# Gated cross-attention layers with feed-forward blocks and low-bit weight quantization

A Trainium2 kernel in Tile, and a series of changes to it. Each change is traced through the code, then its result is given.

The kernel keeps `s.x` on chip and runs attention and feed-forward layers over it, with most matmuls done as three products of high and low parts by `mm3`. `l0x` walks 64 units and `l1x` 32, and each loop prepares scores, softmax parts and weight splits a few units ahead in slots that `Ring` objects hand out. Beside them `L3W` quantizes 34 weight blocks into `s.w3` and `s.d3`: a block enters `s.fpa` at slot 18 or 22, is rounded with scratch at 24, and leaves from slot 26 or 27 through `w3.store()`. `l0x` runs 26 of these jobs, split at a `yield` over two units, and `l1x` runs the other 8. Tile orders overlapping accesses as the code issues them, so a slot holds what the last issued writer put there.

## The inputs

The reference program's inputs, by name, type and shape:

~~~text
x: float32 [2, 256, 512]
ctx_4096: float32 [2, 512, 512]
g_xattn: float32 [4]
g_ffn: float32 [4]
L0_xattn_Wq: float32 [512, 4096]
L0_xattn_Wk: float32 [512, 512]
L0_xattn_Wv: float32 [512, 512]
L0_xattn_Wo: float32 [4096, 512]
L0_ffn_W_org: float32 [512, 512]
L0_ffn_lora_down: float32 [8, 512, 64]
L0_ffn_lora_up: float32 [8, 64, 512]
L0_ffn_lora_keys: float32 [8, 128]
L0_ffn_Wq: float32 [128, 512]
L1_xattn_Wq: float32 [1536, 512]
L1_xattn_Wk: float32 [384, 512]
L1_xattn_Wv: float32 [384, 512]
L1_xattn_Wo: float32 [512, 1536]
L1_ffn_route_w: float32 [8, 512]
L1_ffn_A: float32 [8, 16, 512]
L1_ffn_Bw: float32 [8, 512, 16]
L2_xattn_Wq: float32 [512, 512]
L2_xattn_Wk: float32 [512, 128]
L2_xattn_Wv: float32 [512, 128]
L2_xattn_Wo: float32 [512, 512]
L2_ffn_gate_w: float32 [1376, 512]
L2_ffn_up_w: float32 [1376, 512]
L2_ffn_down_w: float32 [512, 1376]
L2_ffn_gate_a: float32 [16, 512]
L2_ffn_gate_b: float32 [1376, 16]
L2_ffn_up_a: float32 [16, 512]
L2_ffn_up_b: float32 [1376, 16]
L2_ffn_down_a: float32 [16, 1376]
L2_ffn_down_b: float32 [512, 16]
L3_xattn_x1_scale: float32 [1]
L3_xattn_x1_zp: float32 [1]
L3_xattn_x2_scale: float32 [1]
L3_xattn_x2_zp: float32 [1]
L3_ffn_w_gate: float32 [1376, 512]
L3_ffn_w_up: float32 [1376, 512]
L3_ffn_w_down: float32 [512, 1376]
~~~

## The kernel

This version passes the check below. Parts that the changes do not touch are left out, as marked.

~~~python
from contextlib import ExitStack
import concourse.bass as bass
import concourse.tile as tile
from concourse import mybir
from concourse.masks import make_identity
from concourse._compat import with_exitstack
FP = mybir.dt.float32
FR = mybir.dt.float32r
BF = mybir.dt.bfloat16
F16 = mybir.dt.float16
F8 = mybir.dt.float8e4
I32 = mybir.dt.int32
AF = mybir.ActivationFunctionType
ALU = mybir.AluOpType
AX = mybir.AxisListType
PSUM = bass.MemoryType.PSUM
DRAM = bass.MemoryType.DRAM
T = 512
D = 512
KC = 4
EPS = 1e-5
MAGIC = 12582912.0
KB = 256
FRA = 100
FRB = 20
HB = 48
FPA = 28
NH = 1376
ORDER = ("tensor","vector","scalar","gpsimd","sync")
HC = [(i * 128, min(128, NH - i * 128)) for i in range(11)]
class State:
    pass
def f(ap):
    return ap.bitcast(FP) if ap.dtype == FR else ap
def shaped(ap, dims):
    if len(dims) == 1:
        return ap
    if len(dims) == 2:
        return ap.rearrange("p (a b) -> p a b", b=dims[1])
    return ap.rearrange("p (a b c) -> p a b c", b=dims[1], c=dims[2])
def prod(dims):
    n = 1
    for d in dims:
        n *= d
    return n
class Mem:
    def __init__(self, s):
        self.s = s
    def fr(self, kb, *dims, p=128):
        n, o = prod(dims), int(kb * KB)
        if kb < FRA:
            assert o + n <= FRA * KB
            t = self.s.fra
        else:
            o -= FRA * KB
            assert o + n <= FRB * KB
            t = self.s.frb
        return shaped(t[:p, o:o + n], dims)
    def fp(self, kb, *dims, p=128, dt=FP):
        n, o = prod(dims), int(kb * KB)
        if dt == BF:
            t, o = self.s.fpa.bitcast(BF), 2 * o
        else:
            t = self.s.fpa if dt == FP else self.s.fpa.bitcast(dt)
        return shaped(t[:p, o:o + n], dims)
    def h16(self, kb, *dims, p=128):
        o = int(kb * 512)
        assert o + prod(dims) <= HB * 512
        return shaped(self.s.half[:p, o:o + prod(dims)], dims)
    def hl(self, kb, *dims, p=128):
        n = prod(dims) / KB
        return [self.fr(kb, *dims, p=p), self.fr(kb + n, *dims, p=p)]
class Ring:
    def __init__(self, offs):
        self.offs, self.i = list(offs), 0
    def next(self):
        o = self.offs[self.i % len(self.offs)]
        self.i += 1
        return o
def split(nc, raw, hi, lo, hi_eng="act", lo_eng="dve"):
    if hi_eng == "act":
        ins = nc.scalar.copy(hi, raw)
    elif hi_eng == "dve":
        ins = nc.vector.tensor_copy(hi, raw)
    else:
        ins = nc.gpsimd.tensor_scalar(hi, raw, 1.0, 1.0, ALU.mult, ALU.mult)
    if lo_eng == "dve":
        nc.vector.tensor_sub(lo, raw, f(hi))
    else:
        nc.gpsimd.tensor_sub(lo, raw, f(hi))
    return ins
def evac(nc, ps, hi, lo, scale=1.0):
    nc.scalar.activation(hi, ps, AF.Copy, scale=scale)
    if isinstance(scale, float) and scale == 1.0:
        nc.vector.tensor_sub(lo, ps, f(hi))
    else:
        nc.vector.scalar_tensor_tensor(lo, ps, scale, f(hi), ALU.mult, ALU.subtract)
def mm3(nc, ps, a, b, start, stop):
    nc.tensor.matmul(ps, a[0], b[0], start=start, stop=False)
    nc.tensor.matmul(ps, a[0], b[1], start=False, stop=False)
    return nc.tensor.matmul(ps, a[1], b[0], start=False, stop=stop)
def after(s, ins, dma):
    if dma is None:
        return
    info = mybir.DependencyInfo(mybir.DependencyClass.NoSync, mybir.DependencyReason.SCHED_ONLY)
    s.tc.add_manual_dep(ins.ins, dma.ins.name, info, reason="bank held until the load lands")
class InOrder:
    def __init__(self, s, engine):
        self.s, self.engine, self.on, self.last = s, engine, False, None
# ... lines 110 to 118 left out
    def __init__(self, s, nc):
        self.nc = nc
        self.tensor, self.vector, self.scalar, self.gpsimd, self.sync = (
            InOrder(s, e) for e in (nc.tensor, nc.vector, nc.scalar, nc.gpsimd, nc.sync))
    def order(self, *names):
        for n in ("tensor", "vector", "scalar", "gpsimd", "sync"):
            e = getattr(self, n)
            e.on, e.last = n in names, None
def pm(s, name, *dims, dt=FP):
    return s.pm.tile([128] + list(dims), dt, tag="m", name=name)
def small(s, tag, n=1, group="w"):
    w = 8 if n <= 8 else 16
    bufs = {"w8": 28, "w16": 8, "q16": 6}[f"{group}{w}"]
    return s.small.tile([128, w], FP, tag=f"{group}{w}", name=tag, bufs=bufs)[:, :n]
def load_split(s, dram, hi, lo, hi_eng="act", lo_eng="dve", ring=None, behind=None):
    raw = s.m.fp((ring or s.raw).next(), *hi.shape[1:], p=hi.shape[0])
    s.nc.sync.dma_start(raw, dram)
    after(s, split(s.nc, raw, hi, lo, hi_eng, lo_eng), behind)
# ... lines 137 to 151 left out
def layernorm(s, tb, outs):
    m, rs = ln_rs(s, tb, len(outs))
    for t, out in enumerate(outs):
        s.nc.vector.tensor_scalar(out, s.x[:, tb + t, :], m[:, t:t + 1], rs[:, t:t + 1], ALU.subtract, ALU.mult)
def ln_stats(s, b, slots=None):
    s.xns[b] = [s.m.fp(o, D) for o in slots or (s.xn.next(), s.xn.next())]
    layernorm(s, 2 * b, s.xns[b])
def ln_t(s, b, sums=None):
    nc = s.nc
    for t, xn in enumerate(s.xns.pop(b)):
# ... lines 162 to 172 left out
def add_x(s, tb, ps, g):
    with s.tc.high_priority(offset=200):
        s.nc.vector.scalar_tensor_tensor(s.x[:, tb, :], ps, g, s.x[:, tb, :], ALU.mult, ALU.add)
def setup(ctx, tc, x_d, gx_d, gf_d, ctxT_d, ctx_d):
# ... lines 177 to 180 left out
    const = ctx.enter_context(tc.tile_pool(name="const", bufs=1))
    s.const = const
    s.small = ctx.enter_context(tc.tile_pool(name="small", bufs=4))
    s.dram = ctx.enter_context(tc.tile_pool(name="scratch", bufs=1, space=DRAM))
    s.pm = ctx.enter_context(tc.tile_pool(name="pm", bufs=4, space=PSUM))
    s.psS = ctx.enter_context(tc.tile_pool(name="psS", bufs=2, space=PSUM))
    s.x = const.tile([128, 4, D], FP, name="x")
    s.fra = const.tile([128, FRA * KB], FR, name="fra")
    s.fpa = const.tile([128, FPA * KB], FP, name="fpa")
    s.frb_pool = tc.tile_pool(name="frb", bufs=1)
    pool = s.frb_pool.__enter__()
    s.frb = pool.tile([128, FRB * KB], FR, name="frb")
    s.half = pool.tile([128, HB * 512], F16, name="half")
# ... lines 194 to 198 left out
    s.ident = const.tile([128, 128], FP, name="ident")
    make_identity(nc, s.ident)
    nc = s.nc
    s.cmax2, s.cmax, s.hmax = (const.tile([128] + d, FP, name=f"cmax{i}") for i, d in enumerate(([2, KC], [KC], [KC])))
    s.identb = const.tile([128, 128], BF, name="identb")
    nc.vector.tensor_copy(s.identb, s.ident)
    s.nhalf = const.tile([128, 2], FP, name="nhalf")
    nc.gpsimd.memset(s.nhalf, -0.5)
    g = const.tile([128, 8], FP, name="g")
    s.g = const.tile([128, 8], FP, name="gt")
    s.gx_d, s.gf_d, s.graw = gx_d, gf_d, g
    return s
def load_gains(s):
    nc = s.nc
    nc.sync.dma_start(s.graw[:, 0:4], s.gx_d.unsqueeze(0).to_broadcast([128, 4]))
    nc.sync.dma_start(s.graw[:, 4:8], s.gf_d.unsqueeze(0).to_broadcast([128, 4]))
    nc.scalar.activation(s.g, s.graw, AF.Tanh)
def load_x(s):
    for b in range(2):
        s.nc.sync.dma_start(s.x[:, 2 * b:2 * b + 2, :], s.x_d[b].rearrange("(t p) d -> p t d", p=128))
class Half:
    def __init__(self, s):
        self.s = s
        self.sv, self.out = (s.const.tile([128, 1], FP, name=f"hs{i}") for i in range(2))
# ... lines 223 to 235 left out
def amax(s, out, src):
    s.nc.vector.tensor_reduce(out, f(src), AX.X, ALU.max, apply_absolute_value=True)
class Attn:
    def __init__(self, s, HD, kT, v, ering, pring, eTring):
        self.s, self.HD, self.kT, self.v = s, HD, kT, v
        self.e, self.p, self.eT = ering, pring, eTring
        self.sps, self.es, self.ss, self.ps, self.eTs = {}, {}, {}, {}, {}
    def scores(self, q, g, key, b, qb):
        s, nc = self.s, self.s.nc
        sps = s.psS.tile([128, 1024], FP, tag="S", name="S")
# ... lines 246 to 250 left out
    def exps(self, key, qb):
# ... lines 252 to 259 left out
        self.es[key, qb] = e
    def sums(self, key):
        s, nc = self.s, self.s.nc
        rs = small(s, "rs", 2)
        nc.vector.reciprocal(rs, self.ss[key])
        nc.vector.tensor_scalar(rs, rs, 2.0 ** 14, None, ALU.mult)
        self.ss[key] = rs
    def parts(self, key):
        s, nc = self.s, self.s.nc
        rs = self.ss.pop(key)
        p = self.ps[key] = s.m.h16(self.p.next(), 4, 768)
        for qb in range(2):
            e, hi, lo = self.es.pop((key, qb)), p[:, qb, :], p[:, 2 + qb, :]
            nc.scalar.activation(hi, e, AF.Copy, scale=rs[:, qb:qb + 1])
            nc.vector.scalar_tensor_tensor(lo, e, rs[:, qb:qb + 1], hi, ALU.mult, ALU.subtract)
    def turn(self, key):
        t = self.eTs[key] = self.s.m.h16(self.eT.next(), 24, 128)
        self.s.nc.sync.dma_start_transpose(t, self.ps.pop(key).rearrange("p a k -> p (a k)"))
    def values(self, g, key, b):
        s, nc = self.s, self.s.nc
        ps = pm(s, "avp", 512)
        eT = self.eTs.pop(key).rearrange("p (i q c) k -> p i q c k", i=2, q=2)
        out = ps[:self.HD, :256].rearrange("p (q k) -> p q k", q=2)
        for c in range(6):
            tb = 4 * b + c if c < 4 else 8 + 2 * b + c - 4
            mm3(nc, out, [self.v(g, i, tb) for i in range(2)], [eT[:, i, :, c, :] for i in range(2)], c == 0, c == 5)
        return ps
def l0x(s, nxt_layer, w3, wq_d, wk_d, wv_d, wo_d):
# ... lines 288 to 296 left out
    def ks(nb, kc):
        if nb < 2:
            return [cT[nb][i][:, kc, :] for i in range(2)]
        return [s.xT[i][:, kc, :] for i in range(2)]
    def kproj(nb):
        ps = [pm(s, "kps", 512) for _ in range(4)]
        order = [(kc, g) for kc in range(KC) for g in range(4)]
        for kc, g in order if nb == 0 else sorted(order, key=lambda z: z[1]):
            mm3(nc, ps[g], [w[:, kc, g * 128:(g + 1) * 128] for w in wk], ks(nb, kc), kc == 0, kc == KC - 1)
            if kc == KC - 1:
                evac(nc, ps[g], *[kTb[g][i][:, nb * 512:(nb + 1) * 512] for i in range(2)])
    for kc in range(KC):
        load_split(s, wk_d[:, kc, :], wk[0][:, kc, :], wk[1][:, kc, :], ring=pr)
# ... lines 310 to 331 left out
    nc.vector.tensor_scalar(s.hmax, s.cmax, 23.0, None, ALU.max)
    half.set(s.hmax, wmax)
    def vproj(tb):
        ps = pm(s, "vps", 4, 128)
        for kc in range(KC):
            a = [t[:, (tb % 4) * 128:(tb % 4 + 1) * 128] for t in ks(tb // 4, kc)]
            mm3(nc, ps.rearrange("p a b -> p (a b)"), a, [w[:, kc % 2, :] for w in (wv01, wv23)[kc // 2]],
                kc == 0, kc == KC - 1)
        evac(nc, ps.rearrange("p a b -> p (a b)"), vb[0][:, tb, :], vb[1][:, tb, :], half.sv)
    wqr, wor, qr = Ring([84, 76]), Ring([96, 64, 100, 104]), Ring([72, 80, 68])
    orr = Ring([88, 90, 92, 94])
    at = Attn(s, 128, lambda g, i: kTb[g][i], lambda g, i, tb: vb[i][:, tb, g * 128:(g + 1) * 128],
              Ring([0, 3, 6, 9]), Ring([24, 30]), Ring([36, 42]))
    q, qps, wq, wo, oT, raws, rawr = {}, {}, {}, {}, {}, {}, Ring([12, 14, 16, 20])
    scale = 1.0 / 128.0 ** 0.5
    wq_d = wq_d.rearrange("h p a b -> h p (a b)")
    def emit_load(name, d, h):
        raws[name, h] = m.fp(rawr.next(), 512)
        nc.sync.dma_start(raws[name, h], d[h])
    def emit_split_w(name, h):
        if name == "q":
            t = wq[h] = m.hl(wqr.next(), KC, 128)
            dst = [z.rearrange("p a b -> p (a b)") for z in t]
        else:
            dst = wo[h] = m.hl(wor.next(), D)
        split(nc, raws.pop((name, h)), *dst, lo_eng="pool")
    def emit_q(h, part=None):
        if part != 1:
            qps[h] = pm(s, "qps", 512)
        for kc in range(KC) if part is None else range(2 * part, 2 * part + 2):
            mm3(nc, qps[h], [w[:, kc, :] for w in wq[h]], [t[:, kc, :] for t in s.xT], kc == 0, kc == KC - 1)
        if part == 0:
            return
        q[h] = m.hl(qr.next(), T)
        if part is None:
            evac_q(h)
    def evac_q(h):
        evac(nc, qps.pop(h), q[h][0], q[h][1], scale)
    def emit_wo(hp, b, qb):
        ps = pm(s, "wops", 512)
        for j in range(2):
            mm3(nc, ps, [o[:, qb * 128:(qb + 1) * 128] for o in oT[2 * hp + j, b]], wo[2 * hp + j], j == 0, j == 1)
        add_x(s, 2 * b + qb, ps, gain)
    units = [(2 * hp + j, b) for hp in range(16) for b in range(2) for j in range(2)]
    def emit_s(u):
        if u < len(units):
            h, b = units[u]
            for qb in range(2):
                at.scores(q[h], h // 8, (h, b), b, qb)
    def emit_e(u):
        if u < len(units):
            for qb in range(2):
                at.exps(units[u], qb)
    def emit_split_of(n):
        hp, k = n // 4, n % 4
        name, h = (("o", 2 * hp + 1), ("q", 2 * hp + 5), ("o", 2 * hp + 2), ("q", 2 * hp + 6))[k]
        return (name, h) if h < 32 else None
    emit_load("q", wq_d, 0)
    emit_load("q", wq_d, 1)
    emit_load("o", wo_d, 0)
    for tb in range(8):
        vproj(tb)
    emit_split_w("q", 0)
    emit_q(0)
    emit_load("q", wq_d, 2)
    emit_s(0)
    emit_e(0)
    emit_split_w("q", 1)
    emit_q(1)
    emit_s(1)
    at.sums(units[0])
    at.parts(units[0])
    at.turn(units[0])
    emit_e(1)
    for tb in range(8, 12):
        vproj(tb)
    emit_s(2)
    emit_split_w("o", 0)
    emit_load("q", wq_d, 3)
    at.sums(units[1])
    at.parts(units[1])
    at.turn(units[1])
    emit_e(2)
    emit_split_w("q", 2)
    emit_q(2)
    at.sums(units[2])
    at.parts(units[2])
    emit_split_w("q", 3)
    emit_load("q", wq_d, 4)
    emit_load("o", wo_d, 1)
    emit_q(3)
    emit_split_w("q", 4)
    emit_load("q", wq_d, 5)
    early = nxt_layer.load(Ring([22, 24, 26]))
    job = None
    nc.order(*ORDER)
    for u, (h, b) in enumerate(units):
        hp, k = u // 4, u % 4
        if u % 2 and u > 3:
            w3.store()
        if u % 2 and 0 < u < 52:
            w3.load(u // 2)
        w = emit_split_of(u + 2)
        if w:
            emit_load(w[0], wq_d if w[0] == "q" else wo_d, w[1])
        ps = at.values(h // 8, (h, b), b)
        if u + 2 < len(units):
            at.turn(units[u + 2])
        emit_s(u + 3)
        oT[h, b] = m.hl(orr.next(), 256)
        evac(nc, ps[:, :256], oT[h, b][0], oT[h, b][1], half.out)
        emit_e(u + 3)
        if 2 <= u < 54:
            if u % 2 == 0:
                job = w3.step(False)
                next(job)
            else:
                list(job)
        if u >= 56:
            next(early, None)
            if u >= 59:
                next(early, None)
        more = u + 3 < len(units)
        if more:
            at.sums(units[u + 3])
        if k >= 2:
            emit_wo(hp, 0, k - 2)
        elif hp > 0:
            emit_wo(hp - 1, 1, k)
        part = (1, 0, 1, 0)[k]
        h2 = 2 * hp + (3, 4, 4, 5)[k]
        if 3 < h2 < 32:
            emit_q(h2, part)
        if more:
            at.parts(units[u + 3])
        if part and 3 < h2 < 32:
            evac_q(h2)
        w = emit_split_of(u)
        if w:
            emit_split_w(*w)
    ln_stats(s, 0)
    nc.order()
    nxt_layer.load_keys()
    nxt_layer.ln(0)
    for qb in range(2):
        emit_wo(15, 1, qb)
    ln_stats(s, 1)
def selector(nc, t, width):
    n = t.shape[1]
    nc.gpsimd.memset(t, 1.0)
    nc.gpsimd.affine_select(out=t, in_=t, compare_op=ALU.is_ge, fill=0.0, base=0,
                            pattern=[[1, n]], channel_multiplier=-width)
    nc.gpsimd.affine_select(out=t, in_=t, compare_op=ALU.is_ge, fill=0.0, base=width - 1,
                            pattern=[[-1, n]], channel_multiplier=width)
class L0F:
    def __init__(self, s, worg_d, ld_d, lu_d, keys_d, wq_d):
        self.s, self.d = s, (worg_d, ld_d, lu_d, keys_d, wq_d)
        self.sums, self.ops, self.q, self.e, self.cf, self.hT = {}, {}, {}, {}, {}, {}
    def load(self, ring):
        s, nc, m = self.s, self.s.nc, self.s.m
        self.worg, self.ld = ([[t[:, kc, :] for t in m.hl(o, KC, D)] for kc in range(KC)] for o in (16, 32))
        self.lu = [[m.fr(108 + 2 * kc, D), m.fr((116, 118, 64, 66)[kc], D)] for kc in range(KC)]
        for w, d in zip((self.worg, self.ld, self.lu), self.d):
            for kc in range(KC):
                load_split(s, d[:, kc, :], w[kc][0], w[kc][1], lo_eng="dve" if kc % 2 else "pool", ring=ring)
                yield
    def load_keys(self):
        s, nc, m = self.s, self.s.nc, self.s.m
        self.wq, self.sel, self.keys = m.fp(0, KC, 128), m.fp(3, 512, p=8), m.fp(6, 8)
        nc.sync.dma_start(self.wq, self.d[4])
        nc.sync.dma_start(self.keys, self.d[3])
        selector(nc, self.sel, 64)
    def xT(self, b):
        return [t[:, :, b * 256:(b + 1) * 256] for t in self.s.xT]
    def ln(self, b):
        self.sums[b] = small(self.s, "sums", 2 * KC)
        ln_t(self.s, b, self.sums[b])
    def base(self, b, t):
        s = self.s
        if t == 0:
            self.ops[b] = s.psS.tile([128, 2, 512], FP, tag="S", name="ops0f")
# ... lines 513 to 515 left out
    def query(self, b):
        s, nc = self.s, self.s.nc
        mean = small(s, "mean", KC)
        nc.vector.tensor_add(mean, self.sums[b][:, 0:KC], self.sums[b][:, KC:2 * KC])
        ps = pm(s, "qps0f", 512)
        for kc in range(KC):
            nc.tensor.matmul(ps[:, 0:1], self.wq[:, kc, :], mean[:, kc:kc + 1], start=kc == 0, stop=kc == KC - 1)
        self.q[b] = small(s, "q0f")
        nc.vector.tensor_scalar(self.q[b], ps[:, 0:1], 1.0 / 256.0, 1.0 / 128.0 ** 0.5, ALU.mult, ALU.mult)
    def scores(self, b):
        s, nc = self.s, self.s.nc
        ps = pm(s, "sps0f", 512)
        nc.tensor.matmul(ps[0:1, 0:8], self.q[b], self.keys, start=True, stop=True)
        nm, ss, rs = (small(s, t)[:1] for t in ("nm0f", "ss0f", "rs0f"))
        e = self.e[b] = small(s, "e0f", 8)[:1]
# ... lines 531 to 534 left out
    def coef(self, b):
        s, nc = self.s, self.s.nc
        tps = pm(s, "tps0f", 512)
        nc.tensor.transpose(tps[0:8, 0:1], self.e[b], s.ident[0:1, 0:1])
        eT = small(s, "eT0f")[:8]
        nc.vector.tensor_copy(eT, tps[0:8, 0:1])
        self.e[b] = eT
    def spread(self, b):
        s, nc = self.s, self.s.nc
        cps = pm(s, "cps0f", 512)
        for c in range(4):
            nc.tensor.matmul(cps[:, c:c + 1], self.sel[:, c * 128:(c + 1) * 128], self.e[b], start=c == 0, stop=c == 3,
                             skip_group_check=True)
        self.cf[b] = small(s, "coef", 4)
# ... lines 549 to 556 left out
    def h_evac(self, b, c, ps):
        s = self.s
        if b not in self.hT:
            self.hT[b] = [s.m.fr(o, 4, 256) for o in ((48, 52), (56, 60))[b]]
        hT = self.hT[b]
        evac(s.nc, ps[:, :256], hT[0][:, c, :], hT[1][:, c, :], self.cf[b][:, c:c + 1])
# ... lines 563 to 583 left out
def l1x(s, l2_kv, w3, l1, wq_d, wk_d, wv_d, wo_d):
# ... lines 585 to 592 left out
    def spread(ps, i, n, dst, scale=1.0):
        evac(nc, ps[0:96, 0:n], *[dst(i, j)[0:96] for j in range(2)], scale)
        evac(nc, ps[96:128, 0:n], *[dst(3, j)[32 * i:32 * i + 32] for j in range(2)], scale)
# ... lines 596 to 601 left out
    def vproj(src, tb):
        ps = pm(s, "vps1", 512)
        for kc in range(KC):
            mm3(nc, ps[:, :384], src(kc), [w[:, kc, :] for w in wv], kc == 0, kc == KC - 1)
        evac(nc, ps[:, :384], vb[0][:, tb, :], vb[1][:, tb, :], half.sv)
    def csrc(h, a, n):
        return lambda kc: [cT[h][i][:, kc, a:a + n] for i in range(2)]
    def xsrc(a, n):
        return lambda kc: [t[:, kc, a:a + n] for t in s.xT]
# ... lines 611 to 635 left out
    def emit_load(name, d, qd, i):
        raws[name, qd, i] = m.fp(rawr.next(), 512)
        nc.sync.dma_start(raws[name, qd, i], d[qd, i])
    def emit_split(name, qd, i, dst):
        split(nc, raws.pop((name, qd, i)), *dst, lo_eng="pool")
    def emit_q(qd, i):
        wq = m.hl(wqr.next(), 512)
        emit_split("q", qd, i, wq)
        ps = pm(s, "qps1", 512)
        for kc in range(KC):
            mm3(nc, ps, [w[:, kc * 128:(kc + 1) * 128] for w in wq], [t[:, kc, :] for t in s.xT], kc == 0, kc == KC - 1)
        for h in (4 * qd + i, 4 * qd + 3):
            if h not in q:
                q[h] = m.hl(qr.next(), T, p=96)
        spread(ps, i, 512, lambda g, j: q[4 * qd + g][j], scale)
    def emit_wo_split(qd, i):
        wo[qd, i] = m.hl(wor.next(), D)
        emit_split("o", qd, i, wo[qd, i])
    def emit_wo(qd, tb):
        ps = pm(s, "wops1", 512)
        b, qb = tb // 2, tb % 2
        for i in range(3):
            mm3(nc, ps, [o[:, qb * 128:(qb + 1) * 128] for o in oT[qd, b, i][1]], wo[qd, i], i == 0, i == 2)
            if qb == 1:
                ofree.append(oT[qd, b, i][0])
        add_x(s, tb, ps, gain)
    units = [(h, b) for h in range(12) for b in range(2)] + [(h, b) for b in range(2) for h in range(12, 16)]
    def emit_s(u):
        if u < len(units):
            h, b = units[u]
            for qb in range(2):
                at.scores(q[h], h // 4, (h, b), b, qb)
            for qb in range(2):
                at.exps((h, b), qb)
    for i in range(3):
        emit_load("q", wq_d, 0, i)
    emit_q(0, 0)
    emit_s(0)
    emit_s(1)
    for tb in range(12):
        vproj(csrc(tb // 4, tb % 4 * 128, 128) if tb < 8 else xsrc((tb - 8) * 128, 128), tb)
        if tb == 3:
            at.sums(units[0])
            at.parts(units[0])
            at.turn(units[0])
        elif tb == 7:
            emit_q(0, 1)
            emit_s(2)
            at.sums(units[1])
            at.parts(units[1])
            at.turn(units[1])
    emit_q(0, 2)
    for u, (h, b) in enumerate(units):
        qd, k = u // 8, u % 8
        ps = at.values(h // 4, (h, b), b)
        if u + 2 < len(units):
            at.sums(units[u + 2])
            at.parts(units[u + 2])
            at.turn(units[u + 2])
        i = h % 4
        if i < 3:
            kb = ofree.pop(0)
            oT[qd, b, i] = (kb, m.hl(kb, 256))
            evac(nc, ps[0:96, :256], *[o[0:96] for o in oT[qd, b, i][1]], half.out[0:96])
        else:
            for i in range(3):
                evac(nc, ps[32 * i:32 * i + 32, :256], *[o[96:128] for o in oT[qd, b, i][1]],
                     half.out[32 * i:32 * i + 32])
        if qd < 3:
            if k in (1, 3, 5):
# ... lines 706 to 708 left out
        if k in (2, 4, 5):
            emit_load("o", wo_d, qd, k // 2 - 1 if k < 5 else 2)
        emit_s(u + 3)
        if k in (4, 6, 7):
            emit_wo_split(qd, k // 2 - 2 if k < 7 else 2)
        if k < 2 and qd > 0:
            emit_wo(qd - 1, k + 2)
        if qd < 3 and k == 7:
            emit_wo(qd, 0)
            emit_wo(qd, 1)
        if 17 <= u < 21:
            l2_kv.load_q(u - 17)
        if u == 22:
            l2_kv.load_w()
        if qd == 3:
            if k == 0:
                l1.load()
                l2_kv.load(0)
            elif k == 3:
                l2_kv.k(0)
            elif k == 4:
                l2_kv.v(0)
            elif k == 5:
                l2_kv.k(1)
            elif k == 6:
                l2_kv.v(1)
            elif k == 7:
                emit_wo(3, 0)
                emit_wo(3, 1)
                ln_stats(s, 0)
                l2_kv.k(2)
        if u % 3 == 0:
            w3.store()
            list(w3.step())
    for tb in range(2, 4):
        emit_wo(3, tb)
    ln_t(s, 0)
    l2_kv.v(2)
    ln_stats(s, 1)
    l1.logits(0)
    l1.h(0)
    l1.route(0)
    l1.weights(0)
    l1.apply(0)
def l1f_prep(s, rw_d):
    nc, c = s.nc, s.const
    s.rw = [c.tile([128, KC, 8], FR, name=f"rw{i}") for i in range(2)]
    raw = s.m.fp(27.5, KC, 8)
    nc.sync.dma_start(raw, rw_d)
    split(nc, raw, s.rw[0], s.rw[1])
    s.rev = c.tile([128, 2, 8], FP, name="rev")
    nc.gpsimd.iota(s.rev, pattern=[[0, 2], [-1, 8]], base=8, channel_multiplier=0,
                   allow_small_or_imprecise_dtypes=True)
    t = s.m.fp(27, 128, p=8)
    selector(nc, t, 16)
    s.sel1 = c.tile([8, 128], FR, name="sel1r")
    nc.vector.tensor_copy(s.sel1, t)
class L1F:
    def __init__(self, s, a_d, bw_d):
        self.s, m = s, s.m
        self.a, self.bw, self.d = m.hl(40, KC, 128), m.hl(44, D), (a_d, bw_d)
        self.lT, self.hps, self.lg, self.rT, self.whs = {}, {}, {}, {}, {}
    def load(self):
        for w, d in zip((self.a, self.bw), self.d):
            load_split(self.s, d, w[0], w[1], "pool", "pool")
    def xT(self, b):
        return [t[:, :, b * 256:(b + 1) * 256] for t in self.s.xT]
# ... lines 776 to 789 left out
    def route(self, b):
        s, nc = self.s, self.s.nc
        tps = pm(s, "tps1f", 2, 8)
        for t in range(2):
            nc.tensor.transpose(tps[:, t, :], self.lT[b][:, t * 128:(t + 1) * 128], s.ident[0:8, 0:8])
        lg, eq = (small(s, t, 16).rearrange("p (t e) -> p t e", e=8) for t in ("lg", "eq"))
        mx, m2 = small(s, "mx", 2), small(s, "m2", 2)
# ... lines 797 to 804 left out
    def weights(self, b):
        s, nc = self.s, self.s.nc
        ps = pm(s, "rps1f", 512)
        for t in range(2):
            nc.tensor.transpose(ps[0:8, t * 128:(t + 1) * 128], self.lg[b][:, t, :], s.ident)
        rT = self.rT[b] = s.m.hl(64, 256, p=8)
        evac(nc, ps[0:8, :256], rT[0], rT[1])
    def apply(self, b):
        s, nc = self.s, self.s.nc
        ps = pm(s, "bps1f", 512)
        for i in range(2):
            nc.tensor.matmul(ps[:, :256], s.sel1, self.rT[b][i], start=i == 0, stop=i == 1)
        rB, wh = s.m.fp(23, 256), s.m.fp(24, 256)
        nc.scalar.copy(rB, ps[:, :256])
        nc.vector.tensor_tensor(wh, self.hps.pop(b)[:, :256], rB, ALU.mult)
        self.whs[b] = s.m.hl(66, 256)
        split(nc, wh, self.whs[b][0], self.whs[b][1])
    def out(self, b):
# ... lines 823 to 827 left out
class L2KV:
    def __init__(self, s, wq_d, wk_d, wv_d):
        self.s, self.wq_d, self.wd, self.c = s, wq_d, (wk_d, wv_d), {}
        s.kst = s.dram.tile([3, 16, 8, 1024], FP, name="kst")
        s.v2st = s.dram.tile([128, 8, 8, 32], F16, name="v2st")
        self.half = s.half2 = Half(s)
# ... lines 834 to 840 left out
    def load_q(self, kc):
        s = self.s
        if kc == 0:
            self.wq = s.m.hl(16, KC, D)
        load_split(s, self.wq_d[:, kc, :], self.wq[0][:, kc, :], self.wq[1][:, kc, :], "pool", "pool")
    def load(self, quarter):
        s, m = self.s, self.s.m
        c = self.c[quarter] = [m.fr(o, KC, 256) for o in (48, 104)]
        sl = slice(quarter * 256, (quarter + 1) * 256)
        for k2 in range(2):
            ks = slice(2 * k2, 2 * k2 + 2)
            load_split(s, s.ctxT[:, ks, sl], c[0][:, ks, :], c[1][:, ks, :], "pool", "pool")
# ... lines 853 to 859 left out
    def k(self, quarter):
        s, nc = self.s, self.s.nc
        ps = self.proj(quarter, 0)
        kk = s.m.fr(60, 2, 256)
        evac(nc, ps[:, :256], kk[:, 0, :], kk[:, 1, :])
        dst = s.kst[:, :, :, quarter * 256:(quarter + 1) * 256].rearrange("p r g t -> (r g) p t")
        nc.sync.dma_start(dst[:, 0:2, :], f(kk))
        nc.sync.dma_start(dst[:, 2, :], f(kk[:, 0, :]))
        ps = self.proj(quarter, 1)
        if quarter < 3:
            self.load(quarter + 1)
        self.vT = s.m.fp(26, 256)
        nc.scalar.copy(self.vT, ps[:, :256])
# ... lines 873 to 883 left out
def l2x(s, l1, kv, nxt_layer, wo_d):
# ... lines 885 to 900 left out
    qst = [[s.dram.tile([3, 16, 2, 4, 256], FP, name=f"qst{c}{b}") for b in range(2)] for c in range(4)]
    def emit_q(c, b):
        ps = pm(s, "q2ps", 512)
        sl = slice(b * 256, (b + 1) * 256)
        for kc in range(KC):
            mm3(nc, ps[:, :256], [w[:, kc, c * 128:(c + 1) * 128] for w in wq], [t[:, kc, sl] for t in s.xT],
                kc == 0, kc == KC - 1)
        qq = m.hl(qqr.next(), 256)
        evac(nc, ps[:, :256], qq[0], qq[1], 0.25)
        st = qst[c][b].rearrange("p r w j t -> (r w j) p t")
        nc.sync.dma_start(st[:, 0:2, :], f(qq[0]).unsqueeze(1).to_broadcast([128, 2, 256]))
        nc.sync.dma_start(st[:, 2, :], f(qq[1]))
        for base in (0, 1):
            nc.sync.dma_start(f(qs[c][64 * base:64 * base + 48, b]),
                              qst[c][b][:, :, base].rearrange("p r j t -> (p r) j t"))
    def emit_kload(g, half=None):
        if half != 1:
            kss[g] = m.fr(ksr.next(), 1024)
# ... lines 919 to 921 left out
    def emit_wload(g):
        wos[g] = m.hl(wor.next(), D)
        load_split(s, wo_d[g], wos[g][0], wos[g][1], lo_eng="pool", ring=wraw, behind=nxt_layer.behind)
    def emit_s(g, b, j):
        hh = 4 * (g % 2) + j
        base = 64 * (hh % 2)
        sps = s.psS.tile([128, 2, 512], FP, tag="S", name="S2")
        for qb in range(2):
            nc.tensor.matmul(sps[:, qb, :], qs[g // 2][base:base + 48, b, hh // 2, qb * 128:(qb + 1) * 128],
                             kss[g][base:base + 48, b * 512:(b + 1) * 512], start=True, stop=True)
        nm, ss, rs = small(s, "nm2", 2), small(s, "ss2", 2), small(s, "rs2", 2)
        nc.vector.tensor_reduce(nm, sps, AX.X, ALU.max, negate=True)
        ee = []
        for qb in range(2):
            e = m.fp(er.next(), 512)
            nc.scalar.activation(e, sps[:, qb, :], AF.Exp, bias=nm[:, qb:qb + 1], accum_out=ss[:, qb:qb + 1])
            ee.append(e)
        es[g, b, j] = ee, ss, rs
# ... lines 940 to 967 left out
    def emit_wo(c, tb):
        sl = slice(tb * 128, (tb + 1) * 128)
        ps = pm(s, "wo2ps", 512)
        for gi in range(2):
            mm3(nc, ps, [t[:, sl] for t in oTs[2 * c + gi]], wos[2 * c + gi], gi == 0, gi == 1)
        add_x(s, tb, ps, gain)
# ... lines 974 to 1038 left out
class L2F:
# ... lines 1040 to 1062 left out
    def fold_w(self, bi, k):
# ... lines 1064 to 1070 left out
        ps = s.psS.tile([128, 4, 256], FP, tag="S", name="wfold")
# ... lines 1072 to 1077 left out
    def fold_dw(self, c):
# ... lines 1079 to 1083 left out
        ps = s.psS.tile([128, 2, 512], FP, tag="S", name="dfold")[:, 0, :]
# ... lines 1085 to 1088 left out
    def hidden(self, c, b):
# ... lines 1090 to 1093 left out
        ps = s.psS.tile([128, 2, 512], FP, tag="S", name="gu2")
# ... lines 1095 to 1098 left out
        sg, hd = m.fp(self.sgr.next(), 256), m.fp(self.hdr.next(), 256)
        self.hT[c, b] = m.hl(self.hr.next(), 256, p=hn)
        with s.tc.high_priority(offset=100):
            nc.scalar.activation(sg[:hn], ps[:hn, 0, :256], AF.Silu)
            nc.vector.tensor_tensor(hd[:hn], sg[:hn], ps[:hn, 1, :256], ALU.mult)
            split(nc, hd[:hn], self.hT[c, b][0], self.hT[c, b][1])
    def down(self, c, b):
        s, nc = self.s, self.s.nc
        for t in range(2):
            tb = 2 * b + t
            if tb not in self.acc:
                self.acc[tb] = pm(s, "acc2", 512)
            self.last = mm3(nc, self.acc[tb], [h[:, t * 128:(t + 1) * 128] for h in self.hT[c, b]], self.dw[c], c == 0, c == 10)
# ... lines 1112 to 1120 left out
    def run(self, beside):
# ... lines 1122 to 1127 left out
        for c, b in order:
            if (c, b) not in self.hT:
                self.hidden(c, b)
            for bk in folds.get((c, b), ()):
                self.fold_w(*bk)
            if (c, b) == (1, 0):
# ... lines 1134 to 1136 left out
                self.behind = None
                list(self.stack("da", 54, 256, ring=self.dwr))
            if prev:
                self.down(*prev)
# ... lines 1141 to 1145 left out
def bc(ap, n=32):
    return ap.unsqueeze(2).to_broadcast([ap.shape[0], ap.shape[1], n])
def blk(ap):
    return ap.rearrange("p (b k) -> p b k", k=32)
def mx_scale(s, src, k, group="w", behind=None):
    nc = s.nc
    p, nb = src.shape[0], src.shape[1]
    am, sc, inv = (small(s, t, 16, group)[:p, :nb] for t in ("am", "sc", "inv"))
    ins = nc.vector.tensor_reduce(am, src, AX.X, ALU.max, apply_absolute_value=True)
    if behind is not None:
        after(s, ins, behind)
    ai = am.bitcast(I32)
    nc.vector.tensor_scalar(ai, ai, 0x7F800000, None, ALU.bitwise_and)
    nc.vector.tensor_scalar(sc, am, k, 2.0 ** -96, ALU.mult, ALU.max)
    nc.vector.reciprocal(inv, sc)
    return sc, inv
class L3W:
    def __init__(self, s, wg_d, wu_d, wd_d):
        nc = s.nc
        self.s, self.done, self.v, self.out = s, 0, {}, None
        s.w3 = [s.dram.tile([NH, D], BF, name=f"w3q{i}") for i in range(2)]
        s.d3 = s.dram.tile([D, 1408], BF, name="d3q")
        zero = s.const.tile([128, 32], BF, name="zero32")
        nc.gpsimd.memset(zero, 0.0)
        self.vr, self.cr, self.qr = Ring([18, 22]), Ring([24]), Ring([26, 27])
        self.jobs = []
        for i, wd in enumerate((wg_d, wu_d)):
            for h0, hn in HC:
                self.jobs.append((wd[h0:h0 + hn, :], s.w3[i][h0:h0 + hn, :]))
        for c in range(4):
            rows = slice(c * 128, (c + 1) * 128)
            for a, n in ((0, 512), (512, 512), (1024, 352)):
                self.jobs.append((wd_d[rows, a:a + n], s.d3[rows, a:a + n]))
            nc.sync.dma_start(s.d3[rows, NH:], zero)
    def load(self, j):
        if j < len(self.jobs):
            p, n = self.jobs[j][0].shape
            self.v[j] = self.s.m.fp(self.vr.next(), n, p=p)
            self.s.nc.sync.dma_start(self.v[j], self.jobs[j][0])
    def step(self, ahead=True):
        j = self.done
        if j >= len(self.jobs):
            return
        nc, m = self.s.nc, self.s.m
        if j not in self.v:
            self.load(j)
        self.done += 1
        p, n = self.jobs[j][0].shape
        v, c, out = self.v.pop(j), m.fp(self.cr.next(), n, p=p), m.fp(self.qr.next(), n, p=p, dt=BF)
        if ahead:
            self.load(j + 1)
        sc, inv = mx_scale(self.s, blk(v), 0.25, "q")
        nc.gpsimd.tensor_tensor(blk(v), blk(v), bc(inv), ALU.mult)
        yield
        nc.vector.tensor_scalar(v, v, 6.0, -6.0, ALU.min, ALU.max)
        nc.vector.tensor_scalar(c.bitcast(I32), v.bitcast(I32), 0x7F800000, None, ALU.bitwise_and)
        nc.vector.tensor_scalar(c, c, 1.0, 1.5 * 2.0 ** 22, ALU.max, ALU.mult)
        nc.gpsimd.tensor_tensor(v, v, c, ALU.add)
        nc.gpsimd.tensor_tensor(v, v, c, ALU.subtract)
        nc.gpsimd.tensor_tensor(blk(out), blk(v), bc(sc), ALU.mult)
        self.out = self.jobs[j][1], out
    def store(self):
        if self.out:
            self.s.nc.sync.dma_start(*self.out)
        self.out = None
def l3_load(s, i, behind):
    if i == 0:
        s.wT3 = [s.l3p.tile([128, KC, NH], BF, name=f"wT3{i}") for i in range(2)]
        s.dT3 = s.l3p.tile([128, 11, D], BF, name="dT3")
    t, d = ((s.wT3[0], s.w3[0]), (s.wT3[1], s.w3[1]), (s.dT3, s.d3))[i]
    after(s, s.nc.sync.dma_start_transpose(t, d), behind)
class L3:
    def __init__(self, s, s1_d, z1_d, s2_d, z2_d):
        nc, wp = s.nc, s.l3p
        self.s = s
        sz = wp.tile([128, 4], FP, name="sz")
# ... lines 1222 to 1224 left out
        k = wp.tile([128, 10], FP, name="kq")
# ... lines 1226 to 1232 left out
        nc.vector.scalar_tensor_tensor(kc, c1, 512.0, c2, ALU.mult, ALU.mult)
        nc.gpsimd.memset(off, -MAGIC)
        self.k, self.kb = (i1, z1, c2g, gs, off), (i2, z2, c1, kc)
        self.ones = wp.tile([128, 128], BF, name="ones_bf")
        nc.gpsimd.memset(self.ones, 1.0)
        self.B = wp.tile([128, 2, 4, D], BF, name="Bq")
        self.pick = s.m.fr(58.5, 128, p=33)
        nc.gpsimd.memset(f(self.pick), 0.0)
        for r in (0, 32):
            nc.gpsimd.tensor_scalar(self.pick[r:r + 1], self.ones[r:r + 1], 1.0, 1.0, ALU.mult, ALU.mult)
        self.SB = [s.m.fr(o, D, p=33) for o in (52, 64)]
        self.tr, self.sgr, self.itr, self.iTr = Ring([16, 26, 18, 20]), Ring([0, 2]), Ring([4, 6]), Ring([8, 11])
        self.raw, self.A, self.sA, self.xq, self.xqT, self.iq, self.iT = {}, {}, {}, {}, {}, {}, {}
    def load(self, i):
        s = self.s
        self.raw[i] = s.m.fp(self.tr.next(), D)
        s.nc.sync.dma_start(self.raw[i], s.ctx[i // 4, (i % 4) * 128:(i % 4 + 1) * 128, :])
# ... lines 1250 to 1257 left out
    def colsum(self, b):
        s, nc = self.s, self.s.nc
        i2, z2, c1, kc = self.kb
        ps = s.psS.tile([128, 2, 512], FP, tag="S", name="sbps")[:, 0, :]
        for c in range(4):
            nc.tensor.matmul(ps, self.ones, self.B[:, b, c, :], start=c == 0, stop=c == 3)
        t = s.m.fp(self.tr.next(), D)[0:33]
        nc.vector.tensor_scalar(t, ps[0:33], c1[0:33], kc[0:33], ALU.mult, ALU.add)
        nc.vector.tensor_copy(self.SB[b], t)
        nc.vector.tensor_sub(self.SB[b][32:33], t[32:33], f(self.SB[b][32:33]))
    def quant(self, t0, n=1):
# ... lines 1269 to 1275 left out
        for k in range(n):
# ... lines 1277 to 1280 left out
            self.A[tb] = s.l3t.tile([128, D], BF, tag="Aq", name="Aq")
# ... lines 1282 to 1285 left out
    def turn(self, src, tag, behind=None):
        s, nc = self.s, self.s.nc
        ps = pm(s, tag + "p", 4, 128, dt=BF)
        for c in range(4):
            ins = nc.tensor.transpose(ps[:, c, :], src[:, c * 128:(c + 1) * 128], s.identb)
            if behind is not None:
                after(s, ins, behind)
        out = s.l3t.tile([128, 4, 128], BF, tag=tag, name=tag)
        nc.scalar.copy(out, ps)
        return out
    def attend(self, tb):
        s, nc = self.s, self.s.nc
        AT = self.turn(self.A.pop(tb), "AT")
# ... lines 1299 to 1303 left out
    def norm(self, t0, n=1):
# ... lines 1305 to 1308 left out
        for k in range(n):
# ... lines 1310 to 1312 left out
            self.xq[tb] = s.l3t.tile([128, D], BF, tag="xq", name="xq")
            self.fp6(self.xq[tb], xn)
    def fp6(self, out, src):
# ... lines 1316 to 1319 left out
        y = s.l3t.tile([128, D], F8, tag="y8", name="y8")[:, :n]
        z = s.l3t.tile([128, D], BF, tag="z", name="z")[:, :n]
# ... lines 1322 to 1324 left out
    def turn_x(self, tb, behind=None):
        self.xqT[tb] = self.turn(self.xq.pop(tb), "xqT", behind)
    def hidden(self, tb, i):
# ... lines 1328 to 1330 left out
        gu = s.psS.tile([128, 2, 512], FP, tag="S", name="gu3")
# ... lines 1332 to 1338 left out
        self.iq[tb, i] = s.l3t.tile([128, D], BF, tag="iq", name="iq", bufs=4)
# ... lines 1340 to 1414 left out
def close_frb(s):
    s.frb_pool.__exit__(None, None, None)
    s.frb = None
    s.l3p = s.ctx_stack.enter_context(s.tc.tile_pool(name="l3p", bufs=1))
    s.l2raw = s.l3p.tile([128, KC, 256], FP, name="l2raw")
    s.l3t = s.ctx_stack.enter_context(s.tc.tile_pool(name="l3t", bufs=2))
# ... lines 1421 to 1423 left out
    def at(names):
        return [a[n] for n in names.split()]
# ... lines 1426 to 1444 left out
_NAMES = ("x gx gf ctxT ctx l0wq l0wk l0wv l0wo worg ld lu keys wq0f l1wq l1wk l1wv l1wo rw a1f bw "
# ... lines 1446 to 1449 left out
    def pk(w):
        return c(w.reshape(4, 128, -1).transpose(1, 0, 2))
# ... lines 1452 to 1456 left out
    def rows3(w):
        o = np.zeros((3, 2, 16, w.shape[1]), w.dtype)
        o[:, 0] = w
        return o.reshape(96, -1)
# ... lines 1461 to 1495 left out
def kernel(**inputs):
# ... lines 1497 to 1502 left out
    for name in _NAMES:
        arr = lay[name]
        arrays["in_" + name] = arr
        args.append(nc.dram_tensor("in_" + name, arr.shape, mybir.dt.from_np(arr.dtype), kind="ExternalInput").ap())
    args.append(nc.dram_tensor("out_0", (2, 256, 512), FP, kind="ExternalOutput").ap())
# ... lines 1508 to 1512 left out
~~~

## The check

Each version is built for the chip and then run in the instruction-level simulator with its race detector on. The run must end, and the outputs must be finite and agree with the reference within bounds. A version can fail by a data race (a PSUM bank conflict among them), a semaphore race, a deadlock, NaN or inf, wrong values, a read of memory that it has not written, or a refusal by the build. The simulator fills memory that was never written with NaN and refuses most reads of bytes that still belong to an earlier tile. Tile gives a tile its slot at its first write; tiles of one tag take their slots in the order in which the code first writes them, while other ready work may be reordered; a deadlock over slots is found when the kernel is built.

## Change 1, to the kernel above

~~~diff
--- before.py
+++ after.py
@@ -26,7 +26,8 @@
 HB = 48
 FPA = 28
 NH = 1376
-ORDER = ("tensor","vector","scalar","gpsimd","sync")
+ORDER = ("tensor", "vector", "scalar")
+W0 = 0
 HC = [(i * 128, min(128, NH - i * 128)) for i in range(11)]
 class State:
     pass
@@ -391,6 +392,9 @@
     emit_load("o", wo_d, 0)
     for tb in range(8):
         vproj(tb)
+        if tb >= W0:
+            list(w3.step())
+            w3.store()
     emit_split_w("q", 0)
     emit_q(0)
     emit_load("q", wq_d, 2)
@@ -442,10 +446,10 @@
         evac(nc, ps[:, :256], oT[h, b][0], oT[h, b][1], half.out)
         emit_e(u + 3)
         if 2 <= u < 54:
-            if u % 2 == 0:
+            if u % 4 == 2:
                 job = w3.step(False)
                 next(job)
-            else:
+            elif u % 4 == 3:
                 list(job)
         if u >= 56:
             next(early, None)
@@ -737,7 +741,7 @@
                 emit_wo(3, 1)
                 ln_stats(s, 0)
                 l2_kv.k(2)
-        if u % 3 == 0:
+        if u % 2 == 0:
             w3.store()
             list(w3.step())
     for tb in range(2, 4):
@@ -1178,7 +1182,7 @@
                 self.jobs.append((wd_d[rows, a:a + n], s.d3[rows, a:a + n]))
             nc.sync.dma_start(s.d3[rows, NH:], zero)
     def load(self, j):
-        if j < len(self.jobs):
+        if j < len(self.jobs) and j not in self.v:
             p, n = self.jobs[j][0].shape
             self.v[j] = self.s.m.fp(self.vr.next(), n, p=p)
             self.s.nc.sync.dma_start(self.v[j], self.jobs[j][0])
~~~

The change runs w3 jobs inside the first vproj loop, drops gpsimd and sync from ORDER, halves the step rate in l0x, raises it in l1x, and makes load skip a job present in self.v. Two things are to be checked: whether all 34 jobs are stepped and stored by the end of l1x, and whether w3.load(u // 2) leaves intact the vr slot of a job between next(job) and list(job).

The `vproj` loop runs `w3.step()` for jobs 0 to 7. In l0x `u % 4 == 2` holds at u = 2, 6, ..., 50, which gives 13 jobs, 8 to 20, each stored at the next odd unit after its `list(job)`. In l1x jobs 21 to 33 take 13 of the 16 even units, and u = 26 stores the last. All 34 jobs are stepped and stored.

Each of the first eight steps loads one job ahead, so `vr.next()` has run nine times: job 8 lies in slot 18 and slot 22 is next. At u = 1 `w3.load(u // 2)` asks for job 0, which has left `self.v`, and fills slot 22. At u = 2 `next(job)` multiplies slot 18 by job 8's `inv`. At u = 3 load(1) takes slot 18, ahead of `list(job)` in that unit.

The clamp and rounding therefore read job 1's raw rows, scaled by job 8's `sc`. Job 17 loses slot 22 to load(19) the same way, but only at u = 39. Rows 1024 to 1151 of `s.w3[0]` are already wrong.

Verdict: it gives wrong values.

Result: the version gave wrong values.

~~~text
output 0 (2, 256, 512): relative error 6.289e+00 (under 2e-2 is asked for); farthest at (1, 77, 4): 2119.254638671875 for -55.26481628417969
~~~

## Change 2, to the kernel above

~~~diff
--- before.py
+++ after.py
@@ -26,7 +26,8 @@
 HB = 48
 FPA = 28
 NH = 1376
-ORDER = ("tensor","vector","scalar","gpsimd","sync")
+ORDER = ("tensor", "vector", "scalar")
+W0 = 0
 HC = [(i * 128, min(128, NH - i * 128)) for i in range(11)]
 class State:
     pass
@@ -391,6 +392,9 @@
     emit_load("o", wo_d, 0)
     for tb in range(8):
         vproj(tb)
+        if tb >= W0:
+            list(w3.step())
+            w3.store()
     emit_split_w("q", 0)
     emit_q(0)
     emit_load("q", wq_d, 2)
@@ -1178,7 +1182,7 @@
                 self.jobs.append((wd_d[rows, a:a + n], s.d3[rows, a:a + n]))
             nc.sync.dma_start(s.d3[rows, NH:], zero)
     def load(self, j):
-        if j < len(self.jobs):
+        if j < len(self.jobs) and j not in self.v:
             p, n = self.jobs[j][0].shape
             self.v[j] = self.s.m.fp(self.vr.next(), n, p=p)
             self.s.nc.sync.dma_start(self.v[j], self.jobs[j][0])
~~~

The change runs eight w3 jobs inside the first vproj loop, takes gpsimd and sync out of ORDER, and makes load skip a job already in self.v. Two things are to be checked: whether the vr slot of a job suspended at its yield stays untouched by w3.load(u // 2) until list(job), and whether each job's self.out is stored before a later step replaces it.

Eight steps in the `vproj` loop, each loading one job ahead, call `vr.next()` nine times. Job 8 then waits in slot 18, and slot 22 is next. At u = 1 `w3.load(u // 2)` asks for job 0; its key was popped long ago, so the guard passes it and slot 22 is filled. At u = 2 `next(job)` pops job 8, multiplies slot 18 by `inv` and stops at the `yield`. At u = 3 load(1) takes slot 18, and `list(job)` follows in the same unit. The clamp and the rounding work on job 1's unscaled rows, and job 8's `sc` multiplies the result. From job 9 on, `step` itself loads into slot 22 and the odd units load into 18, so only job 8 is hit.

In the `vproj` loop a store follows each step. Later, job j finishes at u = 2j - 13 and is stored at u = 2j - 11, before that unit's `list(job)`; job 33 is stored at u = 55. No output is lost, but rows 1024 to 1151 of `s.w3[0]` hold wrong weights.

Verdict: it gives wrong values.

Result: the version gave wrong values.

~~~text
output 0 (2, 256, 512): relative error 2.727e-01 (under 2e-2 is asked for); farthest at (1, 145, 188): -12.559179306030273 for -94.13731384277344
~~~

## Change 3, to the kernel above

~~~diff
--- before.py
+++ after.py
@@ -26,7 +26,8 @@
 HB = 48
 FPA = 28
 NH = 1376
-ORDER = ("tensor","vector","scalar","gpsimd","sync")
+ORDER = ("tensor", "vector", "scalar")
+W0 = 0
 HC = [(i * 128, min(128, NH - i * 128)) for i in range(11)]
 class State:
     pass
@@ -391,6 +392,9 @@
     emit_load("o", wo_d, 0)
     for tb in range(8):
         vproj(tb)
+        if tb >= W0:
+            list(w3.step())
+            w3.store()
     emit_split_w("q", 0)
     emit_q(0)
     emit_load("q", wq_d, 2)
@@ -427,10 +431,10 @@
     nc.order(*ORDER)
     for u, (h, b) in enumerate(units):
         hp, k = u // 4, u % 4
-        if u % 2 and u > 3:
+        if u % 4 == 1:
             w3.store()
-        if u % 2 and 0 < u < 52:
-            w3.load(u // 2)
+            if u < 52:
+                w3.load(w3.done)
         w = emit_split_of(u + 2)
         if w:
             emit_load(w[0], wq_d if w[0] == "q" else wo_d, w[1])
@@ -737,7 +741,7 @@
                 emit_wo(3, 1)
                 ln_stats(s, 0)
                 l2_kv.k(2)
-        if u % 3 == 0:
+        if u % 2 == 0:
             w3.store()
             list(w3.step())
     for tb in range(2, 4):
@@ -1178,7 +1182,7 @@
                 self.jobs.append((wd_d[rows, a:a + n], s.d3[rows, a:a + n]))
             nc.sync.dma_start(s.d3[rows, NH:], zero)
     def load(self, j):
-        if j < len(self.jobs):
+        if j < len(self.jobs) and j not in self.v:
             p, n = self.jobs[j][0].shape
             self.v[j] = self.s.m.fp(self.vr.next(), n, p=p)
             self.s.nc.sync.dma_start(self.v[j], self.jobs[j][0])
~~~

The change runs eight w3 jobs in the first vproj loop, shortens ORDER, moves l0x's w3.store and w3.load(w3.done) to every fourth unit, steps l1x every second unit, and guards load. Two things are to be checked: whether w3.load(w3.done) never takes the vr slot of a job still in progress, and whether every self.out is stored before the next finished job replaces it.

After the `vproj` loop `w3.done` is 8 and job 8 waits in slot 18. At u = 1 `w3.load(w3.done)` asks for job 8 and the guard skips it. At u = 4 `step` loads job 9 into slot 22, and at u = 5 load(10) takes slot 18, which job 8 left at u = 3. The same alternation repeats every four units: the job in progress sits in 22 while 18 is filled. No `vr` slot is taken from an unfinished job.

Steps still come at every even u from 2 to 52, and `list(job)` at every odd u from 3 to 53, but in this loop `w3.store()` runs only at `u % 4 == 1`. Job 8 finishes at u = 3 and is stored at u = 5. Job 9 finishes at u = 5, after that unit's store, and the next store is at u = 9. At u = 7 job 10 replaces `self.out`, so job 9 is never stored; jobs 11, 13, ..., 31 go the same way.

Job 9 is rows 1152 to 1279 of `s.w3[0]`. `l3_load` with `i == 0`, which must come first because it creates the tiles, transposes that tensor and reads rows nobody wrote.

Verdict: it produces NaN or inf.

Result: the version produced NaN or inf.

~~~text
NonfiniteError: w3q0_103 has 65536 nan elements, 9.30232558139535%
~~~

## Change 4, to the kernel above

~~~diff
--- before.py
+++ after.py
@@ -26,7 +26,8 @@
 HB = 48
 FPA = 28
 NH = 1376
-ORDER = ("tensor","vector","scalar","gpsimd","sync")
+ORDER = ("tensor", "vector", "scalar", "sync")
+W0 = 0
 HC = [(i * 128, min(128, NH - i * 128)) for i in range(11)]
 class State:
     pass
@@ -391,6 +392,9 @@
     emit_load("o", wo_d, 0)
     for tb in range(8):
         vproj(tb)
+        if tb >= W0:
+            list(w3.step())
+            w3.store()
     emit_split_w("q", 0)
     emit_q(0)
     emit_load("q", wq_d, 2)
@@ -414,8 +418,6 @@
     emit_e(2)
     emit_split_w("q", 2)
     emit_q(2)
-    at.sums(units[2])
-    at.parts(units[2])
     emit_split_w("q", 3)
     emit_load("q", wq_d, 4)
     emit_load("o", wo_d, 1)
@@ -427,33 +429,35 @@
     nc.order(*ORDER)
     for u, (h, b) in enumerate(units):
         hp, k = u // 4, u % 4
-        if u % 2 and u > 3:
+        if u % 4 == 1:
             w3.store()
-        if u % 2 and 0 < u < 52:
-            w3.load(u // 2)
+            if u < 52:
+                w3.load(w3.done)
         w = emit_split_of(u + 2)
         if w:
             emit_load(w[0], wq_d if w[0] == "q" else wo_d, w[1])
         ps = at.values(h // 8, (h, b), b)
-        if u + 2 < len(units):
-            at.turn(units[u + 2])
-        emit_s(u + 3)
-        oT[h, b] = m.hl(orr.next(), 256)
-        evac(nc, ps[:, :256], oT[h, b][0], oT[h, b][1], half.out)
-        emit_e(u + 3)
         if 2 <= u < 54:
-            if u % 2 == 0:
+            if u % 4 == 2:
                 job = w3.step(False)
                 next(job)
-            else:
+            elif u % 4 == 3:
                 list(job)
         if u >= 56:
             next(early, None)
             if u >= 59:
                 next(early, None)
-        more = u + 3 < len(units)
+        more = u + 2 < len(units)
         if more:
-            at.sums(units[u + 3])
+            at.sums(units[u + 2])
+        oT[h, b] = m.hl(orr.next(), 256)
+        evac(nc, ps[:, :256], oT[h, b][0], oT[h, b][1], half.out)
+        if more:
+            at.parts(units[u + 2])
+            at.turn(units[u + 2])
+        w = emit_split_of(u)
+        if w:
+            emit_split_w(*w)
         if k >= 2:
             emit_wo(hp, 0, k - 2)
         elif hp > 0:
@@ -462,13 +466,10 @@
         h2 = 2 * hp + (3, 4, 4, 5)[k]
         if 3 < h2 < 32:
             emit_q(h2, part)
-        if more:
-            at.parts(units[u + 3])
         if part and 3 < h2 < 32:
             evac_q(h2)
-        w = emit_split_of(u)
-        if w:
-            emit_split_w(*w)
+        emit_s(u + 3)
+        emit_e(u + 3)
     ln_stats(s, 0)
     nc.order()
     nxt_layer.load_keys()
@@ -1178,7 +1179,7 @@
                 self.jobs.append((wd_d[rows, a:a + n], s.d3[rows, a:a + n]))
             nc.sync.dma_start(s.d3[rows, NH:], zero)
     def load(self, j):
-        if j < len(self.jobs):
+        if j < len(self.jobs) and j not in self.v:
             p, n = self.jobs[j][0].shape
             self.v[j] = self.s.m.fp(self.vr.next(), n, p=p)
             self.s.nc.sync.dma_start(self.v[j], self.jobs[j][0])
~~~

The change moves eight w3 jobs into the first vproj loop, runs one per four units in l0x, reorders that loop's softmax, split and score calls, drops gpsimd from ORDER, and guards load. Two things are to be checked: whether the steps left in l0x and l1x finish and store all 34 jobs, and whether each e, p, eT and q ring slot is read for the last time before its reuse.

The `vproj` loop finishes jobs 0 to 7 and l0x 8 to 20. In l1x `u % 3 == 0` gives 11 calls, jobs 21 to 31. `qr` alternates 26 and 27, so job 30, at u = 27, writes its 352 bf16 values at slot 26. At u = 29 `l2_kv.k(1)` sets `self.vT = s.m.fp(26, 256)` and copies 256 fp32 words over it. The store at u = 30 then reads halves of fp32 words as bf16, and some low halves are NaN patterns.

There is a second fault: job 31 is never stored and jobs 32 and 33 never run. It is met later, because `s.d3` is read into `s.l3p`, opened by `close_frb`, while l1x still uses `s.frb`.

At the ring slots, unit u + 3 takes the `e` pair that `parts(u + 1)` read one iteration earlier. Unit u + 2 takes the `p` slot that `turn(u)` has read and the `eT` slot that `at.values` has just read. `q[2hp+4]`, made at k = 2, replaces `q[2hp+1]`, last scored at k = 0. These hold; the damaged output decides.

Verdict: it produces NaN or inf.

Result: the version produced NaN or inf.

~~~text
NonfiniteError: fpa_71 has 94 nan elements, 0.20862926136363635%
~~~

## Change 5, to the kernel above

~~~diff
--- before.py
+++ after.py
@@ -26,7 +26,8 @@
 HB = 48
 FPA = 28
 NH = 1376
-ORDER = ("tensor","vector","scalar","gpsimd","sync")
+ORDER = ("tensor", "vector", "scalar")
+W0 = 4
 HC = [(i * 128, min(128, NH - i * 128)) for i in range(11)]
 class State:
     pass
@@ -391,6 +392,9 @@
     emit_load("o", wo_d, 0)
     for tb in range(8):
         vproj(tb)
+        if tb >= W0:
+            list(w3.step())
+            w3.store()
     emit_split_w("q", 0)
     emit_q(0)
     emit_load("q", wq_d, 2)
@@ -427,10 +431,10 @@
     nc.order(*ORDER)
     for u, (h, b) in enumerate(units):
         hp, k = u // 4, u % 4
-        if u % 2 and u > 3:
+        if u % 4 == 1:
             w3.store()
-        if u % 2 and 0 < u < 52:
-            w3.load(u // 2)
+            if u < 52:
+                w3.load(w3.done)
         w = emit_split_of(u + 2)
         if w:
             emit_load(w[0], wq_d if w[0] == "q" else wo_d, w[1])
@@ -442,10 +446,10 @@
         evac(nc, ps[:, :256], oT[h, b][0], oT[h, b][1], half.out)
         emit_e(u + 3)
         if 2 <= u < 54:
-            if u % 2 == 0:
+            if u % 4 == 2:
                 job = w3.step(False)
                 next(job)
-            else:
+            elif u % 4 == 3:
                 list(job)
         if u >= 56:
             next(early, None)
@@ -737,7 +741,7 @@
                 emit_wo(3, 1)
                 ln_stats(s, 0)
                 l2_kv.k(2)
-        if u % 3 == 0:
+        if u % 2 == 0:
             w3.store()
             list(w3.step())
     for tb in range(2, 4):
@@ -1178,7 +1182,7 @@
                 self.jobs.append((wd_d[rows, a:a + n], s.d3[rows, a:a + n]))
             nc.sync.dma_start(s.d3[rows, NH:], zero)
     def load(self, j):
-        if j < len(self.jobs):
+        if j < len(self.jobs) and j not in self.v:
             p, n = self.jobs[j][0].shape
             self.v[j] = self.s.m.fp(self.vr.next(), n, p=p)
             self.s.nc.sync.dma_start(self.v[j], self.jobs[j][0])
~~~

The change runs w3 jobs from the fifth vproj call (W0 = 4), steps one per four units in l0x and one per two in l1x, shortens ORDER, and guards load. Two things are to be checked: whether w3.load(w3.done) keeps each vr slot intact until its job ends, and whether the steps and stores through l1x's last unit cover every row of s.w3 and s.d3.

Four steps in the `vproj` loop run jobs 0 to 3 and load job 4 into slot 18. At u = 1 `w3.load(w3.done)` skips job 4, which u = 2 and u = 3 process. At u = 5 load(5) takes slot 22, and each later load comes at `u % 4 == 1`, two units after the previous `list(job)`. No load falls between `next(job)` and `list(job)`, so the `vr` slots hold.

l0x ends with job 16. In l1x the 16 even units run job 17 + u / 2, so jobs 17 to 32. Job 30 runs at u = 26 and, since `qr` gives even jobs slot 26, leaves 352 bf16 values there. At u = 27 `l2_kv.k(0)` puts `self.vT` at `s.m.fp(26, 256)` and copies 256 fp32 words over them. The store at u = 28 reads those words as bf16 pairs, and some low halves are NaN patterns.

Job 32 is also never stored and job 33 never stepped, which leaves part of `s.d3` unwritten. That tensor is read into `s.l3p`, opened only after `s.frb` closes behind l1x, so the damaged store comes first.

Verdict: it produces NaN or inf.

Result: the version produced NaN or inf.

~~~text
NonfiniteError: fpa_71 has 86 nan elements, 0.19087357954545456%
~~~
